# A change to a kernel

A Trainium2 kernel in Tile for eight cores. Each change is traced through the code before it is run; then its result is given, and at the end why.

## The inputs

From the reference program:

~~~python
kernel_name = 'mk_macaron_d1_jaxref_r8_78276a'
~~~

The reference program's inputs, by name, type and shape, before any split over the cores:

~~~text
L0_attn_hidden_states: bfloat16 [8, 512, 128]
L0_attn_Wq: bfloat16 [128, 128]
L0_attn_Wk: bfloat16 [128, 128]
L0_attn_Wv: bfloat16 [128, 128]
L0_attn_Wg: bfloat16 [128, 128]
L0_attn_Wo: bfloat16 [128, 128]
L0_attn_lepe_w: bfloat16 [128, 1, 5]
L0_attn_lepe_b: bfloat16 [128]
L0_ffn_shared_gate: bfloat16 [256, 128]
L0_ffn_shared_up: bfloat16 [256, 128]
L0_ffn_shared_down: bfloat16 [128, 256]
L0_ffn_gate_w: bfloat16 [8, 128, 256]
L0_ffn_up_w: bfloat16 [8, 128, 256]
L0_ffn_down_w: bfloat16 [8, 256, 128]
L0_ffn_router_w: bfloat16 [8, 128]
L0_ffn_routing_bias: bfloat16 [8]
~~~

## The kernel

This version passes the check below. Lines that stand in the diff are not repeated here, as marked.

~~~python
import numpy as np
import ml_dtypes
from concourse import mybir, bass
B16 = mybir.dt.bfloat16
F32 = mybir.dt.float32
U32 = mybir.dt.uint32
ALU = mybir.AluOpType
ACTF = mybir.ActivationFunctionType
DEP = mybir.DependencyInfo(mybir.DependencyClass.NoSync, mybir.DependencyReason.DATA)
NT = 4
EPS = 1e-5
W8 = 136
def input_shard_spec():
    return {"L0_attn_hidden_states": (("core_a", "core_b", "hbm"), None, None)}
def _tables():
    p = np.arange(128)
    inv = 1.0 / 10000.0 ** (np.arange(0, 16, 2, dtype=np.float64) / 16)
    s = 4 * p[None, :] + np.arange(NT)[:, None]
    d = p % 16
    ang = s[None] * inv[d % 8][:, None, None]
    sgn = np.where(d < 8, -1.0, 1.0)[:, None, None]
    qt = np.stack([0.25 * np.cos(ang), 0.25 * sgn * np.sin(ang)], axis=1).reshape(128, 1024)
    sk = 4 * p[:, None] + np.arange(NT)[None, :]
    dk = np.arange(16)
    angk = sk[:, :, None] * inv[dk % 8][None, None, :]
    sg = np.where(dk < 8, -1.0, 1.0)
    kt = np.stack([np.cos(angk), np.sin(angk) * sg], axis=2).reshape(128, NT * 32)
    mask = (p[:, None] // 16 == p[None, :] // 16).astype(np.float64)
# ... lines 29 to 35 stand in the diff
    out = outs[0]
    big_np, id_np, tie_np = _tables()
    big_d = nc.inline_tensor(big_np, name="big_tab")
    id_d = nc.inline_tensor(id_np, name="id_tab")
    tie_d = nc.inline_tensor(tie_np, name="tie_tab")
    A = {k[len("L0_attn_"):]: v for k, v in ins.items() if k.startswith("L0_attn_")}
    Fi = {k[len("L0_ffn_"):]: v for k, v in ins.items() if k.startswith("L0_ffn_")}
    with (
        tc.sbuf_pool(name="cst", bufs=1) as cst,
        tc.sbuf_pool(name="act", bufs=1) as act,
        tc.sbuf_pool(name="wrk", bufs=3) as wrk,
        tc.psum_pool(name="ps", bufs=1) as ps,
    ):
# ... lines 49 to 80 stand in the diff
        kt = big[:, 1024:1152].rearrange("p (j t d) -> p j t d", j=NT, t=2)
# ... lines 82 to 135 stand in the diff
            xn = act.tile([128, n, 128], B16, name="xn" + nm)
            tp = misc([128, n, 128], B16, "tp" + nm)
            for j in range(n):
                nc.vector.tensor_scalar(
                    out=xn[:, j, :], in0=xs[:, j, :], scalar1=mv[:, j, 0:1], scalar2=rstd[:, j:j + 1],
# ... lines 141 to 195 stand in the diff
                    rd = [sd[:, c, :] for c in range(2)]
                    xu = xh
                else:
                    lg = [gw[:, e, :].rearrange("h (p c) -> h c p", c=2)[:, c, :] for c in range(2)]
# ... lines 200 to 214 stand in the diff
                    nc.tensor.matmul(g[:, c, :], lhsT=lg[c], rhs=xh, start=True, stop=True)
                s = wrk.tile([128, 2, 256], B16, tag="s", bufs=12, name="s")
                nc.scalar.activation(out=s[:], in_=g[:], func=ACTF.Silu)
                u = ps.tile([128, 2, 256], F32, tag="u", bufs=2, name="u")
# ... lines 219 to 375 stand in the diff
        def mid2():
            attn_conv(1)
            attn_back(1)
            ln3(1)
# ... lines 380 to 395 stand in the diff
~~~

## The check

Each version is built for the chip and then run in the instruction-level simulator with its race detector on. The run must end, and the outputs must be finite and agree with the reference within bounds. A version can fail by a data race, a semaphore race, a deadlock, NaN or inf, wrong values, a read of memory that it has not written, or a refusal by the build. The simulator fills memory that was never written with NaN and refuses most reads of bytes that still belong to an earlier tile. Tile gives a tile its slot at its first write; tiles of one tag take their slots in the order in which the code first writes them, while other ready work may be reordered; a deadlock over slots is found when the kernel is built.

## Change 1, to the kernel above

~~~diff
--- before.py
+++ after.py
@@ -29,7 +29,7 @@
     mask8 = (p[:, None] // 16 == np.arange(8)[None, :]).astype(np.float64)
     big = np.concatenate([qt, kt, mask, mask8], axis=1).astype(ml_dtypes.bfloat16)
     ident = np.eye(128).astype(ml_dtypes.bfloat16)
-    tie = np.tile(1.0 - np.arange(8) * 2.0 ** -22, (128, 1)).astype(np.float32)
+    tie = np.tile(-1e-6 * np.arange(1, 9), (2, 1)).astype(ml_dtypes.bfloat16)
     return big, ident, tie
 def kernel(tc, ins, outs):
     nc = tc.nc
@@ -49,32 +49,34 @@
         def misc(shape, dt, name):
             return ps.tile(shape, dt, tag="m", bufs=2, name=name)
         x0 = cst.tile([128, NT, 128], B16, name="x0")
-        nc.sync.dma_start(out=x0[:], in_=A["hidden_states"][0].rearrange("(p j) d -> p j d", j=NT))
+        xv = A["hidden_states"][0].rearrange("(p j) d -> p j d", j=NT)
+        nc.sync.dma_start(out=x0[:], in_=xv)
         ident = cst.tile([128, 128], B16, name="ident")
         nc.scalar.dma_start(out=ident[:], in_=id_d[:, :])
+        r_r = cst.tile([8, 128], B16, name="r_r")
+        nc.sync.dma_start(out=r_r[:], in_=Fi["router_w"][:, :])
         sg_r = cst.tile([128, 2, 128], B16, name="sg_r")
-        nc.sync.dma_start(out=sg_r[:], in_=Fi["shared_gate"][:, :].rearrange("(p c) h -> p c h", c=2))
+        nc.scalar.dma_start(out=sg_r[:], in_=Fi["shared_gate"][:, :].rearrange("(p c) h -> p c h", c=2))
         su_r = cst.tile([128, 2, 128], B16, name="su_r")
         nc.scalar.dma_start(out=su_r[:], in_=Fi["shared_up"][:, :].rearrange("(p c) h -> p c h", c=2))
-        sd_r = cst.tile([128, 256], B16, name="sd_r")
-        nc.sync.dma_start(out=sd_r[:], in_=Fi["shared_down"][:, :])
-        r_r = cst.tile([8, 128], B16, name="r_r")
-        nc.gpsimd.dma_start(out=r_r[:], in_=Fi["router_w"][:, :])
+        bt = cst.tile([2, 8], B16, name="bt")
+        nc.gpsimd.dma_start(out=bt[:], in_=tie_d[:, :])
+        nc.gpsimd.dma_start(out=bt[0:1, :], in_=Fi["routing_bias"][:].unsqueeze(0))
         bias_b = cst.tile([128, 8], B16, name="bias_b")
         nc.gpsimd.dma_start(out=bias_b[:], in_=Fi["routing_bias"][:].unsqueeze(0).to_broadcast([128, 8]))
-        tie = cst.tile([128, 8], F32, name="tie")
-        nc.gpsimd.dma_start(out=tie[:], in_=tie_d[:, :])
         gw = cst.tile([128, 8, 256], B16, name="gw")
         uw = cst.tile([128, 8, 256], B16, name="uw")
         dw = cst.tile([128, 8, 256], B16, name="dw")
+        sd_r = cst.tile([128, 256], B16, name="sd_r")
         for lo, hi in ((0, 2), (2, 8)):
             nc.sync.dma_start(out=gw[:, lo:hi, :], in_=Fi["gate_w"][lo:hi].rearrange("e h i -> h e i"))
+            if lo == 0:
+                nc.sync.dma_start(out=sd_r[:], in_=Fi["shared_down"][:, :])
             nc.sync.dma_start(out=uw[:, lo:hi, :], in_=Fi["up_w"][lo:hi].rearrange("e h i -> h e i"))
             nc.sync.dma_start(out=dw[:, lo:hi, :], in_=Fi["down_w"][lo:hi].rearrange("e (p c) h -> p e (c h)", c=2))
-        wr = {}
-        for n in ("Wk", "Wv", "Wg", "Wq", "Wo"):
-            wr[n] = cst.tile([128, 128], B16, name="r" + n)
-            nc.sync.dma_start(out=wr[n][:], in_=A[n][:, :])
+        wr = cst.tile([128, 5, 128], B16, name="wr")
+        for i, n in enumerate(("Wk", "Wv", "Wg", "Wq", "Wo")):
+            nc.sync.dma_start(out=wr[:, i, :], in_=A[n][:, :])
         big = cst.tile([128, 1024 + 128 + W8], B16, name="big")
         nc.sync.dma_start(out=big[:], in_=big_d[:, :])
         qt = big[:, 0:1024].rearrange("p (t j s) -> p t j s", t=2, j=NT)
@@ -82,54 +84,41 @@
         mask = big[:, 1152:1152 + W8]
         lw = cst.tile([128, 5], B16, name="lw")
         nc.gpsimd.dma_start(out=lw[:], in_=A["lepe_w"][:, 0, :])
-        lbr = cst.tile([1, 128], B16, name="lbr")
-        nc.gpsimd.dma_start(out=lbr[:], in_=A["lepe_b"][:].unsqueeze(0))
+        lbb = cst.tile([128, 1], B16, name="lbb")
+        nc.gpsimd.dma_start(out=lbb[:], in_=A["lepe_b"][:].unsqueeze(1))
         nhalf = cst.tile([128, NT], F32, name="nhalf")
         nc.gpsimd.memset(nhalf[:], -0.5)
-        ones = cst.tile([128, 1], B16, name="ones")
-        nc.gpsimd.memset(ones[:], 1.0)
-        row1 = cst.tile([1, 128], B16, name="row1")
+        onec = cst.tile([128, 1], B16, name="onec")
+        nc.gpsimd.memset(onec[:], 1.0 / 128.0)
+        row1 = cst.tile([2, 128], B16, name="row1")
         nc.gpsimd.memset(row1[:], 1.0)
-        vrow = cst.tile([1, W8], B16, name="vrow")
-        nc.gpsimd.memset(vrow[:, 128:W8], 512.0)
+        c512 = cst.tile([1, 8], B16, name="c512")
+        nc.gpsimd.memset(c512[:], 512.0)
         xp = act.tile([128, NT, 130], B16, name="xp")
         nc.gpsimd.memset(xp[:, :, 0:1], 0.0)
         nc.gpsimd.memset(xp[:, :, 129:130], 0.0)
-        vg = act.tile([128, NT, 2, W8], B16, name="vg")
-        nc.gpsimd.memset(vg[:, :, 0, 128:W8], 1.0)
+        lb = cst.tile([128, 1], F32, name="lb")
+        nc.gpsimd.tensor_copy(out=lb[:], in_=lbb[:])
         tps = misc([128, 8, 128], B16, "tps")
         for c in range(2):
             nc.tensor.transpose(tps[:, c, :], sg_r[:, c, :], ident[:])
             nc.tensor.transpose(tps[:, 2 + c, :], su_r[:, c, :], ident[:])
+        for c in range(2):
             nc.tensor.transpose(tps[:, 4 + c, :], sd_r[:].rearrange("h (p c) -> h c p", c=2)[:, c, :], ident[:])
         sgu = cst.tile([128, 4, 128], B16, name="sgu")
         nc.scalar.activation(out=sgu[:], in_=tps[:, 0:4, :], func=ACTF.Copy)
         sd = cst.tile([128, 2, 128], B16, name="sd")
         nc.scalar.activation(out=sd[:], in_=tps[:, 4:6, :], func=ACTF.Copy, scale=0.5)
-        rsum = cst.tile([8, 1], F32, name="rsum")
-        nc.vector.reduce_sum(out=rsum[:], in_=r_r[:], axis=mybir.AxisListType.X)
-        rmean = cst.tile([8, 1], F32, name="rmean")
-        nc.vector.tensor_scalar(out=rmean[:], in0=rsum[:], scalar1=1.0 / 128.0, scalar2=None, op0=ALU.mult)
-        rc = cst.tile([8, 128], F32, name="rc")
-        nc.vector.tensor_scalar(out=rc[:], in0=r_r[:], scalar1=rmean[:, 0:1], scalar2=None, op0=ALU.subtract)
-        rch = cst.tile([8, 2, 128], B16, name="rch")
-        nc.vector.tensor_copy(out=rch[:, 0, :], in_=rc[:])
-        nc.vector.tensor_tensor(out=rch[:, 1, :], in0=rc[:], in1=rch[:, 0, :], op=ALU.subtract)
-        tpr = misc([128, 3, 8], B16, "tpr")
-        nc.tensor.transpose(tpr[:, 0, :], rch[:, 0, :], ident[0:8, 0:8])
-        nc.tensor.transpose(tpr[:, 1, :], rch[:, 1, :], ident[0:8, 0:8])
-        nc.tensor.transpose(tpr[:, 2, :], r_r[:], ident[0:8, 0:8])
-        rT = cst.tile([128, 3, 8], B16, name="rT")
-        nc.vector.tensor_copy(out=rT[:], in_=tpr[:])
         def stats(xs, nm, n):
             st = act.tile([128, n, 6], F32, name="st" + nm)
             mv = act.tile([128, n, 2], F32, name="mv" + nm)
             for j in range(n):
                 nc.vector.bn_stats(out=st[:, j, :], in_=xs[:, j, :])
+            for j in range(n):
                 nc.vector.bn_aggr(out=mv[:, j, :], in_=st[:, j, :])
             rstd = act.tile([128, n], F32, name="rs" + nm)
             ve = act.tile([128, n], F32, name="ve" + nm)
-            nc.gpsimd.tensor_scalar(out=ve[:], in0=mv[:, :, 1], scalar1=EPS, scalar2=None, op0=ALU.add)
+            nc.vector.tensor_scalar(out=ve[:], in0=mv[:, :, 1], scalar1=EPS, scalar2=None, op0=ALU.add)
             nc.gpsimd.tensor_tensor(out=rstd[:], in0=ve[:], in1=nhalf[:, 0:n], op=ALU.pow)
             return mv, rstd
         def norm_t(xs, mv, rstd, nm, n, dst):
@@ -141,55 +130,51 @@
                     op0=ALU.subtract, op1=ALU.mult)
                 nc.tensor.transpose(tp[:, j, :], xn[:, j, :], ident[:])
             nc.scalar.activation(out=dst, in_=tp[:], func=ACTF.Copy)
-        def routing(lg, rstd, nm, s):
-            l = act.tile([128, 2, 8], F32, name="l" + nm)
-            bb = bias_b[:].unsqueeze(1).to_broadcast([128, 2, 8])
-            if rstd is not None:
-                nc.vector.tensor_tensor(out=l[:], in0=lg, in1=rstd.unsqueeze(2).to_broadcast([128, 2, 8]), op=ALU.mult)
-                nc.vector.tensor_tensor(out=l[:], in0=l[:], in1=bb, op=ALU.add)
-            else:
-                nc.vector.tensor_tensor(out=l[:], in0=lg, in1=bb, op=ALU.add)
+        def routing(l, nm, dma):
             lz = act.tile([128, 2, 8], F32, name="lz" + nm)
-            nc.vector.tensor_scalar(out=lz[:], in0=l[:], scalar1=1e-20, scalar2=None, op0=ALU.add)
+            nc.vector.tensor_scalar(out=lz[:], in0=l, scalar1=1e-20, scalar2=None, op0=ALU.add)
             sl = act.tile([128, 2, 8], F32, name="sl" + nm)
             nc.scalar.activation(out=sl[:], in_=lz[:], func=ACTF.Silu)
             rl = act.tile([128, 2, 8], F32, name="rl" + nm)
             nc.vector.reciprocal(rl[:], lz[:])
-            rt = act.tile([128, 2, 8], F32, name="rt" + nm)
-            nc.vector.tensor_tensor(out=rt[:], in0=rl[:], in1=tie[:].unsqueeze(1).to_broadcast([128, 2, 8]), op=ALU.mult)
-            key = act.tile([128, 2, 8], F32, name="key" + nm)
-            nc.vector.tensor_tensor(out=key[:], in0=sl[:], in1=rt[:], op=ALU.mult)
             m8 = act.tile([128, 2, 8], F32, name="m8" + nm)
             for j in range(2):
-                nc.vector.max(out=m8[:, j, :], in_=key[:, j, :])
-            sel = act.tile([128, 2, 8], F32, name="sel" + nm)
-            nc.vector.tensor_tensor(out=sel[:], in0=key[:], in1=m8[:, :, 1:2].to_broadcast([128, 2, 8]), op=ALU.is_ge)
-            den = act.tile([128, 2, 1], F32, name="den" + nm)
-            nc.vector.scalar_tensor_tensor(out=den[:], in0=m8[:, :, 0:1], scalar=1e-37, in1=m8[:, :, 1:2], op0=ALU.max, op1=ALU.add)
-            rden = act.tile([128, 2, 1], F32, name="rden" + nm)
+                nc.vector.max(out=m8[:, j, :], in_=lz[:, j, :])
+            rs = act.tile([128, 2, 8], F32, name="rs_" + nm)
+            for j in range(2):
+                nc.vector.scalar_tensor_tensor(
+                    out=rs[:, j, :], in0=lz[:, j, :], scalar=m8[:, j, 1:2], in1=rl[:, j, :], op0=ALU.is_ge, op1=ALU.mult)
+            pm = act.tile([128, 2, 8], F32, name="pm" + nm)
+            nc.vector.tensor_tensor(out=pm[:], in0=rs[:], in1=sl[:], op=ALU.mult)
+            den = act.tile([128, 2], F32, name="den" + nm)
+            nc.vector.reduce_sum(out=den[:], in_=pm[:], axis=mybir.AxisListType.X)
+            rden = act.tile([128, 2], F32, name="rden" + nm)
             nc.vector.reciprocal(rden[:], den[:])
-            sk = act.tile([128, 2, 8], F32, name="sk" + nm)
-            nc.vector.tensor_tensor(out=sk[:], in0=sel[:], in1=key[:], op=ALU.mult)
             wv = act.tile([128, 2, 8], B16, name="wv" + nm)
             nc.vector.scalar_tensor_tensor(
-                out=wv[:], in0=sk[:], scalar=0.5, in1=rden[:].to_broadcast([128, 2, 8]), op0=ALU.mult, op1=ALU.mult)
-            return wv
-        ORDER = [-1, 0, 1, 2, 3, 4, 5, 6, 7]
-        def ffn(xh, wv, nm, mid=None):
-            acc = ps.tile([128, 2, 128], F32, tag="acc", bufs=1, name="acc" + nm)
-            first = []
-            def down(h, rhs, last):
-                for j in range(2):
-                    for c in range(2):
-                        m = nc.tensor.matmul(
-                            acc[:, j, :], lhsT=h[:, c, j * 128:(j + 1) * 128], rhs=rhs[c],
-                            start=not first, stop=last and c == 1, skip_group_check=True)
-                        if first:
-                            tc.add_manual_dep(m.ins, first[0].ins.name, DEP, reason="bank cleared first")
-                        else:
-                            first.append(m)
+                out=wv[:], in0=pm[:], scalar=0.5, in1=rden[:].unsqueeze(2).to_broadcast([128, 2, 8]), op0=ALU.mult, op1=ALU.mult)
+            if not dma:
+                return wv, None
+            wtp = misc([8, 2, 128], B16, "wtp" + nm)
+            for j in range(2):
+                nc.tensor.transpose(wtp[:, j, :], wv[:, j, :], ident[:])
+            wT = act.tile([8, 2, 128], B16, name="wT" + nm)
+            nc.vector.tensor_copy(out=wT[:], in_=wtp[:])
+            wb = act.tile([128, 8, 256], B16, name="wb" + nm)
+            wsrc = wT[:].rearrange("e j t -> e (j t)")
+            for e in range(8):
+                nc.sync.dma_start(out=wb[:, e, :], in_=wsrc[e:e + 1, :].unsqueeze(1).to_broadcast([1, 128, 256]))
+            return wv, wb
+        def bank_order(m, first):
+            if first:
+                tc.add_manual_dep(m.ins, first[0].ins.name, DEP, reason="bank cleared first")
+            else:
+                first.append(m)
+        def ffn(xh, w, down, mid=None, offload=(3, 6, 8)):
+            wv, wb = w
             pend = None
-            for n, e in enumerate(ORDER):
+            for n in range(9):
+                e = n - 1
                 if e < 0:
                     lg = [sgu[:, c, :] for c in range(2)]
                     lu = [sgu[:, 2 + c, :] for c in range(2)]
@@ -200,15 +185,17 @@
                     lu = [uw[:, e, :].rearrange("h (p c) -> h c p", c=2)[:, c, :] for c in range(2)]
                     rd = [dw[:, e, c * 128:(c + 1) * 128] for c in range(2)]
                     if e % 2 == 0:
-                        wbp = misc([128, 2, 2, 128], F32, "wbp")
-                        for k in range(2):
-                            for j in range(2):
-                                nc.tensor.matmul(wbp[:, k, j, :], lhsT=wv[:, j, e + k:e + k + 1].to_broadcast([128, 128]),
-                                                 rhs=ident[:], start=True, stop=True)
                         xw = wrk.tile([128, 2, 256], B16, tag="xw", bufs=4, name="xw")
-                        nc.vector.tensor_tensor(
-                            out=xw[:], in0=xh.unsqueeze(1).to_broadcast([128, 2, 256]),
-                            in1=wbp[:].rearrange("p k j t -> p k (j t)"), op=ALU.mult)
+                        xb = xh.unsqueeze(1).to_broadcast([128, 2, 256])
+                        if wb is None:
+                            wbp = misc([128, 2, 2, 128], F32, "wbp")
+                            for k in range(2):
+                                for j in range(2):
+                                    nc.tensor.matmul(wbp[:, k, j, :], lhsT=wv[:, j, e + k:e + k + 1].to_broadcast([128, 128]),
+                                                     rhs=ident[:], start=True, stop=True)
+                            nc.vector.tensor_tensor(out=xw[:], in0=xb, in1=wbp[:].rearrange("p k j t -> p k (j t)"), op=ALU.mult)
+                        else:
+                            nc.gpsimd.tensor_tensor(out=xw[:], in0=xb, in1=wb[:, e:e + 2, :], op=ALU.mult)
                     xu = xw[:, e % 2, :]
                 g = ps.tile([128, 2, 256], F32, tag="g", bufs=2, name="g")
                 for c in range(2):
@@ -219,157 +206,245 @@
                 for c in range(2):
                     nc.tensor.matmul(u[:, c, :], lhsT=lu[c], rhs=xu, start=True, stop=True)
                 h = wrk.tile([128, 2, 256], B16, tag="h", bufs=4, name="h")
-                nc.vector.tensor_tensor(out=h[:], in0=u[:], in1=s[:], op=ALU.mult)
+                if n in offload:
+                    uc = wrk.tile([128, 2, 256], B16, tag="uc", bufs=3, name="uc")
+                    nc.scalar.activation(out=uc[:], in_=u[:], func=ACTF.Copy)
+                    nc.gpsimd.tensor_tensor(out=h[:], in0=uc[:], in1=s[:], op=ALU.mult)
+                else:
+                    nc.vector.tensor_tensor(out=h[:], in0=u[:], in1=s[:], op=ALU.mult)
                 if pend is not None:
                     down(*pend, False)
                 pend = (h, rd)
                 if mid is not None and n == 2:
                     mid()
             down(*pend, True)
-            return acc
+        mv1, rstd1 = zip(*[stats(x0[:, 2 * s:2 * s + 2, :], "a%d" % s, 2) for s in range(2)])
+        rsum = cst.tile([8, 1], F32, name="rsum")
+        nc.vector.reduce_sum(out=rsum[:], in_=r_r[:], axis=mybir.AxisListType.X)
+        rmean = cst.tile([8, 1], F32, name="rmean")
+        nc.vector.tensor_scalar(out=rmean[:], in0=rsum[:], scalar1=1.0 / 128.0, scalar2=None, op0=ALU.mult)
+        rc = cst.tile([8, 128], F32, name="rc")
+        nc.vector.tensor_scalar(out=rc[:], in0=r_r[:], scalar1=rmean[:, 0:1], scalar2=None, op0=ALU.subtract)
+        rch = cst.tile([8, 2, 128], B16, name="rch")
+        nc.vector.tensor_copy(out=rch[:, 0, :], in_=rc[:])
+        nc.vector.tensor_tensor(out=rch[:, 1, :], in0=rc[:], in1=rch[:, 0, :], op=ALU.subtract)
+        xnT1 = act.tile([128, NT, 128], B16, name="xnT1")
+        norm_t(x0[:, 0:2, :], mv1[0], rstd1[0], "a0", 2, xnT1[:, 0:2, :])
+        tpr = misc([128, 3, 8], B16, "tpr")
+        nc.tensor.transpose(tpr[:, 0, :], rch[:, 0, :], ident[0:8, 0:8])
+        nc.tensor.transpose(tpr[:, 1, :], rch[:, 1, :], ident[0:8, 0:8])
+        nc.tensor.transpose(tpr[:, 2, :], r_r[:], ident[0:8, 0:8])
+        rT = cst.tile([128, 3, 8], B16, name="rT")
+        nc.vector.tensor_copy(out=rT[:], in_=tpr[:])
         tx = misc([128, NT, 128], B16, "tx")
         for j in range(NT):
             nc.tensor.transpose(tx[:, j, :], x0[:, j, :], ident[:])
         xT0 = act.tile([128, NT, 128], B16, name="xT0")
         nc.scalar.activation(out=xT0[:], in_=tx[:], func=ACTF.Copy)
-        mv1, rstd1 = stats(x0, "a", NT)
-        xnT1 = act.tile([128, NT, 128], B16, name="xnT1")
         lg1 = misc([128, NT, 8], F32, "lg1")
         for j in range(NT):
             for k in range(2):
                 nc.tensor.matmul(lg1[:, j, :], lhsT=xT0[:, j, :], rhs=rT[:, k, :], start=k == 0, stop=k == 1)
-        lgs1 = act.tile([128, NT, 8], F32, name="lgs1")
-        nc.vector.tensor_copy(out=lgs1[:], in_=lg1[:])
-        wbs = [None, None]
-        norm_t(x0[:, 0:2, :], mv1[:, 0:2, :], rstd1[:, 0:2], "a0", 2, xnT1[:, 0:2, :])
-        wbs[0] = routing(lgs1[:, 0:2, :], rstd1[:, 0:2], "a0", 0)
+        btie = cst.tile([128, 8], F32, name="btie")
+        for e in range(8):
+            nc.gpsimd.tensor_scalar(out=btie[:, e:e + 1], in0=bias_b[:, e:e + 1], scalar1=-(e + 1) * 1e-6, scalar2=None, op0=ALU.add)
+        ls1 = act.tile([128, NT, 8], F32, name="ls1")
+        for s in range(2):
+            for j in range(2):
+                nc.vector.scalar_tensor_tensor(out=ls1[:, 2 * s + j, :], in0=lg1[:, 2 * s + j, :], scalar=rstd1[s][:, j:j + 1],
+                                               in1=btie[:], op0=ALU.mult, op1=ALU.add)
+        w1 = [routing(ls1[:, 0:2, :], "a0", False), None]
+        norm_t(x0[:, 2:4, :], mv1[1], rstd1[1], "a1", 2, xnT1[:, 2:4, :])
         def mid1():
-            norm_t(x0[:, 2:4, :], mv1[:, 2:4, :], rstd1[:, 2:4], "a1", 2, xnT1[:, 2:4, :])
-            wbs[1] = routing(lgs1[:, 2:4, :], rstd1[:, 2:4], "a1", 1)
-        x1 = act.tile([128, NT, 128], F32, name="x1")
-        wkvg = cst.tile([128, 4, 128], B16, name="wkvg")
+            w1[1] = routing(ls1[:, 2:4, :], "a1", True)
+        wk3 = cst.tile([128, 3, 128], B16, name="wk3")
         wqq = cst.tile([128, 2, 128], B16, name="wqq")
-        woT = cst.tile([128, 128], B16, name="woT")
+        wgo = cst.tile([128, 2, 128], B16, name="wgo")
         wcv = cst.tile([128, 5, 128], B16, name="wcv")
-        kk = act.tile([128, NT, 2, 128], B16, name="kk")
-        qq = act.tile([128, 2, NT, 128], B16, name="qq")
         def attn_weights():
-            tps2 = misc([128, 8, 128], B16, "tps2")
-            for i, n in enumerate(("Wk", "Wv", "Wg", "Wq", "Wo")):
-                nc.tensor.transpose(tps2[:, i, :], wr[n][:], ident[:])
+            wsum = cst.tile([128, 4], F32, name="wsum")
+            junk = cst.tile([128, 128], B16, name="junk")
+            for i in range(4):
+                nc.scalar.activation(out=junk[:], in_=wr[:, i, :], func=ACTF.Copy, scale=-1.0 / 128.0, accum_out=wsum[:, i:i + 1])
+            wc = cst.tile([128, 4, 128], B16, name="wc")
+            nc.gpsimd.tensor_tensor(out=wc[:], in0=wr[:, 0:4, :], in1=wsum[:].unsqueeze(2).to_broadcast([128, 4, 128]), op=ALU.add)
+            wvt = cst.tile([128, 5, 128], B16, name="wvt")
+            nc.gpsimd.tensor_tensor(out=wvt[:], in0=wc[:, 1, :].unsqueeze(1).to_broadcast([128, 5, 128]),
+                                    in1=lw[:].unsqueeze(2).to_broadcast([128, 5, 128]), op=ALU.mult)
+            tp2 = misc([128, 8, 128], B16, "tp2")
+            for i, (src, k) in enumerate(((wc, 0), (wc, 1), (wc, 2), (wr, 4), (wc, 3))):
+                nc.tensor.transpose(tp2[:, i, :], src[:, k, :], ident[:])
             def swapped(dst, src):
                 d4 = dst.rearrange("p (n t d) -> p n t d", t=2, d=8)
                 s4 = src.rearrange("p (n t d) -> p n t d", t=2, d=8)
                 for t in range(2):
-                    nc.scalar.activation(out=d4[:, :, t, :], in_=s4[:, :, 1 - t, :], func=ACTF.Copy)
-            nc.scalar.activation(out=wkvg[:, 0, :], in_=tps2[:, 0, :], func=ACTF.Copy)
-            swapped(wkvg[:, 1, :], tps2[:, 0, :])
-            nc.scalar.activation(out=wkvg[:, 2:4, :], in_=tps2[:, 1:3, :], func=ACTF.Copy)
-            nc.scalar.activation(out=wqq[:, 0, :], in_=tps2[:, 3, :], func=ACTF.Copy)
-            swapped(wqq[:, 1, :], tps2[:, 3, :])
-            nc.scalar.activation(out=woT[:], in_=tps2[:, 4, :], func=ACTF.Copy)
-            wvt = cst.tile([128, 5, 128], B16, name="wvt")
-            nc.vector.tensor_tensor(out=wvt[:], in0=wr["Wv"][:].unsqueeze(1).to_broadcast([128, 5, 128]),
-                                    in1=lw[:].unsqueeze(2).to_broadcast([128, 5, 128]), op=ALU.mult)
-            tps3 = misc([128, 8, 128], B16, "tps3")
+                    nc.gpsimd.tensor_copy(out=d4[:, :, t, :], in_=s4[:, :, 1 - t, :])
+            nc.scalar.activation(out=wk3[:, 0:3:2, :], in_=tp2[:, 0:2, :], func=ACTF.Copy)
+            nc.scalar.activation(out=wgo[:], in_=tp2[:, 2:4, :], func=ACTF.Copy)
+            nc.scalar.activation(out=wqq[:, 0, :], in_=tp2[:, 4, :], func=ACTF.Copy)
+            swapped(wk3[:, 1, :], wk3[:, 0, :])
+            swapped(wqq[:, 1, :], wqq[:, 0, :])
+            tp3 = misc([128, 8, 128], B16, "tp3")
             for t in range(5):
-                nc.tensor.transpose(tps3[:, t, :], wvt[:, t, :], ident[:])
-            nc.scalar.activation(out=wcv[:], in_=tps3[:, 0:5, :], func=ACTF.Copy)
-        kvs = [None]
+                nc.tensor.transpose(tp3[:, t, :], wvt[:, t, :], ident[:])
+            nc.scalar.activation(out=wcv[:], in_=tp3[:, 0:5, :], func=ACTF.Copy)
+        res = ps.tile([128, NT * 128], F32, tag="acc", bufs=1, name="res")
+        res_first = []
+        def down1(s):
+            rs = res[:, s * 256:(s + 1) * 256]
+            def add_x0():
+                for j in (2 * s, 2 * s + 1):
+                    bank_order(nc.tensor.matmul(res[:, j * 128:(j + 1) * 128], lhsT=x0[:, j, :], rhs=ident[:], start=not res_first,
+                                                stop=False, skip_group_check=True), res_first)
+            def down(h, rd, last):
+                if rd[0].tensor.name == sd[:].tensor.name:
+                    add_x0()
+                for c in range(2):
+                    bank_order(nc.tensor.matmul(rs, lhsT=rd[c], rhs=h[:, c, :], start=not res_first,
+                                                stop=last and c == 1, skip_group_check=True), res_first)
+            return down
+        x1h = act.tile([128, NT * 128], B16, name="x1h")
+        x1l = act.tile([128, NT * 128], B16, name="x1l")
+        kk = act.tile([128, NT, 2, 128], B16, name="kk")
+        vs = act.tile([128, NT, W8], B16, name="vs")
+        sdc = act.tile([128, NT], B16, name="sdc")
+        qq = act.tile([128, 2, NT, 128], B16, name="qq")
+        gT = act.tile([128, NT * 128], B16, name="gT")
+        lgT = act.tile([128, NT * 128], B16, name="lgT")
+        kvs = ps.tile([128, 512], F32, tag="kvs", bufs=1, name="kvs")
         kv_first = []
-        def attn_front(s, acc):
+        def attn_front(s):
+            hs = slice(256 * s, 256 * s + 256)
             sl = slice(2 * s, 2 * s + 2)
-            nc.vector.tensor_tensor(out=x1[:, sl, :], in0=acc[:], in1=x0[:, sl, :], op=ALU.add)
-            mv, rstd = stats(x1[:, sl, :], "b%d" % s, 2)
-            norm_t(x1[:, sl, :], mv, rstd, "b%d" % s, 2, xp[:, sl, 1:129])
-            if s == 0:
-                kvs[0] = ps.tile([128, 512], F32, tag="kvs", bufs=1, name="kvs")
-            kv = kvs[0]
-            for j in (2 * s, 2 * s + 1):
-                pj = misc([128, 4, 128], F32, "pj")
-                nc.tensor.matmul(pj[:], lhsT=xp[:, j, 1:129], rhs=wkvg[:].rearrange("p a d -> p (a d)"), start=True, stop=True)
-                nc.scalar.activation(out=vg[:, j, :, 0:128], in_=pj[:, 2:4, :], func=ACTF.Copy)
+            nc.scalar.activation(out=x1h[:, hs], in_=res[:, hs], func=ACTF.Copy)
+            sq = act.tile([128, 256], B16, name="sq%d" % s)
+            nc.scalar.activation(out=sq[:], in_=res[:, hs], func=ACTF.Square)
+            stp = misc([128, 2, 2], F32, "stp")
+            for jj in range(2):
+                j = 2 * s + jj
+                nc.tensor.matmul(stp[:, jj, 0:1], lhsT=x1h[:, j * 128:(j + 1) * 128], rhs=onec[:], start=True, stop=True)
+                nc.tensor.matmul(stp[:, jj, 1:2], lhsT=sq[:, jj * 128:(jj + 1) * 128], rhs=onec[:], start=True, stop=True)
+            st = act.tile([128, 2, 2], F32, name="stb%d" % s)
+            nc.vector.tensor_copy(out=st[:], in_=stp[:])
+            ve = act.tile([128, 2], F32, name="veb%d" % s)
+            nc.vector.scalar_tensor_tensor(out=ve[:], in0=st[:, :, 0], scalar=-1.0, in1=st[:, :, 0], op0=ALU.mult, op1=ALU.mult)
+            nc.vector.tensor_tensor(out=ve[:], in0=ve[:], in1=st[:, :, 1], op=ALU.add)
+            nc.vector.tensor_scalar(out=ve[:], in0=ve[:], scalar1=0.0, scalar2=EPS, op0=ALU.max, op1=ALU.add)
+            r2 = act.tile([128, 2], F32, name="r2%d" % s)
+            nc.vector.reciprocal(r2[:], ve[:])
+            rr = act.tile([128, 2], F32, name="rr%d" % s)
+            nc.gpsimd.tensor_tensor(out=rr[:], in0=ve[:], in1=nhalf[:, 0:2], op=ALU.pow)
+            nc.gpsimd.tensor_copy(out=vs[:, sl, 128:W8], in_=rr[:].unsqueeze(2).to_broadcast([128, 2, 8]))
+            nc.gpsimd.tensor_tensor(out=sdc[:, sl], in0=ve[:], in1=rr[:], op=ALU.mult)
+            for jj in range(2):
+                j = 2 * s + jj
+                pj = misc([128, 3, 128], F32, "pj")
+                nc.tensor.matmul(pj[:], lhsT=x1h[:, j * 128:(j + 1) * 128], rhs=wk3[:].rearrange("p a d -> p (a d)"), start=True, stop=True)
                 nc.vector.tensor_tensor(
                     out=kk[:, j, :, :].rearrange("p t (n d) -> p t n d", d=16),
                     in0=pj[:, 0:2, :].rearrange("p t (n d) -> p t n d", d=16),
                     in1=kt[:, j, :, :].unsqueeze(2).to_broadcast([128, 2, 8, 16]), op=ALU.mult)
+                nc.scalar.activation(out=vs[:, j, 0:128], in_=pj[:, 2, :], func=ACTF.Copy, scale=r2[:, jj:jj + 1])
+            for j in (2 * s, 2 * s + 1):
                 last = j == NT - 1
                 for t in range(2):
-                    m = nc.tensor.matmul(kv[:, 0:W8], lhsT=kk[:, j, t, :], rhs=vg[:, j, 0, :],
-                                         start=not kv_first, stop=last and t == 1, skip_group_check=True)
-                    if kv_first:
-                        tc.add_manual_dep(m.ins, kv_first[0].ins.name, DEP, reason="bank cleared first")
-                    else:
-                        kv_first.append(m)
-                m = nc.tensor.matmul(kv[0:1, 256:384], lhsT=ones[:], rhs=vg[:, j, 0, 0:128],
-                                     start=False, stop=last, skip_group_check=True)
-                tc.add_manual_dep(m.ins, kv_first[0].ins.name, DEP, reason="bank cleared first")
+                    bank_order(nc.tensor.matmul(kvs[:, 0:W8], lhsT=kk[:, j, t, :], rhs=vs[:, j, :], start=not kv_first,
+                                                stop=last and t == 1, skip_group_check=True), kv_first)
+                bank_order(nc.tensor.matmul(kvs[:, 256:257], lhsT=vs[:, j, 0:128], rhs=sdc[:, j:j + 1], start=False,
+                                            stop=last, skip_group_check=True), kv_first)
+        def attn_q(s):
+            hs = slice(256 * s, 256 * s + 256)
+            sl = slice(2 * s, 2 * s + 2)
+            rb = misc([128, 2, 128], F32, "rb")
+            for jj in range(2):
+                nc.tensor.matmul(rb[:, jj, :], lhsT=vs[:, 2 * s + jj, 128:129].to_broadcast([128, 128]), rhs=ident[:], start=True, stop=True)
+            nc.vector.tensor_tensor(out=xp[:, sl, 1:129], in0=x1h[:, hs].rearrange("p (j t) -> p j t", j=2), in1=rb[:], op=ALU.mult)
             qp = misc([128, 2, 2, 128], F32, "qp")
             for t in range(2):
                 nc.tensor.matmul(qp[:, t, :, :], lhsT=wqq[:, t, :], rhs=xp[:, sl, 1:129], start=True, stop=True)
             nc.vector.tensor_tensor(out=qq[:, :, sl, :], in0=qp[:], in1=qt[:, :, sl, :], op=ALU.mult)
-        lg2 = act.tile([128, NT, 128], B16, name="lg2")
+            gp = misc([128, 2, 128], F32, "gp")
+            nc.tensor.matmul(gp[:], lhsT=wgo[:, 0, :], rhs=xp[:, sl, 1:129], start=True, stop=True)
+            nc.scalar.activation(out=gT[:, hs], in_=gp[:].rearrange("p j t -> p (j t)"), func=ACTF.Copy)
+            nc.vector.tensor_tensor(out=x1l[:, hs], in0=res[:, hs], in1=x1h[:, hs], op=ALU.subtract)
         def attn_conv(s):
+            hs = slice(256 * s, 256 * s + 256)
+            cv = misc([128, 2, 128], F32, "cv")
+            for jj in range(2):
+                for t in range(5):
+                    jn = 2 * s + jj + t - 2
+                    dp = jn // 4
+                    nc.tensor.matmul(cv[:, jj, :], lhsT=wcv[:, t, :], rhs=xp[:, jn % 4, 1 + dp:129 + dp], start=t == 0, stop=t == 4)
+            nc.vector.scalar_tensor_tensor(out=lgT[:, hs], in0=cv[:].rearrange("p j t -> p (j t)"), scalar=lb[:, 0:1],
+                                           in1=gT[:, hs], op0=ALU.add, op1=ALU.mult)
+        kvb = act.tile([128, W8], B16, name="kvb")
+        vcol = act.tile([128, 1], F32, name="vcol")
+        def attn_kv():
+            nc.vector.tensor_tensor(out=kvb[:], in0=kvs[:, 0:W8], in1=mask, op=ALU.mult)
+            nc.scalar.activation(out=vcol[:], in_=kvs[:, 256:257], func=ACTF.Copy)
+        x2 = [None]
+        x2_first = []
+        def attn_back(s):
+            hs = slice(256 * s, 256 * s + 256)
             sl = slice(2 * s, 2 * s + 2)
-            cv = misc([128, 2, 128], F32, "cv")
-            for jj in range(2):
-                j = 2 * s + jj
-                for t in range(5):
-                    jn = j + t - 2
-                    dp = jn // 4
-                    nc.tensor.matmul(cv[:, jj, :], lhsT=xp[:, jn % 4, 1 + dp:129 + dp], rhs=wcv[:, t, :],
-                                     start=t == 0, stop=False)
-                nc.tensor.matmul(cv[:, jj, :], lhsT=row1[:], rhs=lbr[:], start=False, stop=True)
-            nc.vector.tensor_tensor(out=lg2[:, sl, :], in0=cv[:], in1=vg[:, sl, 1, 0:128], op=ALU.mult)
-        kvb = act.tile([128, W8], B16, name="kvb")
-        def attn_kv():
-            nc.vector.tensor_tensor(out=kvb[:], in0=kvs[0][:, 0:W8], in1=mask, op=ALU.mult)
-            nc.scalar.activation(out=vrow[:, 0:128], in_=kvs[0][0:1, 256:384], func=ACTF.Copy)
-        x2 = act.tile([128, NT, 128], F32, name="x2")
-        def attn_back(s):
-            sl = slice(2 * s, 2 * s + 2)
-            nd = misc([128, 2, W8], F32, "nd")
-            for jj in range(2):
-                j = 2 * s + jj
+            dn = misc([128, 2, 8], F32, "dn")
+            for jj in range(2):
                 for t in range(2):
-                    nc.tensor.matmul(nd[:, jj, :], lhsT=qq[:, t, j, :], rhs=kvb[:], start=t == 0, stop=False)
-                nc.tensor.matmul(nd[:, jj, :], lhsT=row1[:], rhs=vrow[:], start=False, stop=True)
-            rd = act.tile([128, 2, 8], F32, name="rdn%d" % s)
-            nc.vector.reciprocal(rd[:], nd[:, :, 128:W8])
-            t1 = act.tile([128, 2, 128], B16, name="t1%d" % s)
-            nc.vector.tensor_tensor(
-                out=t1[:].rearrange("p j (n d) -> p j n d", d=16), in0=nd[:, :, 0:128].rearrange("p j (n d) -> p j n d", d=16),
-                in1=rd[:].unsqueeze(3).to_broadcast([128, 2, 8, 16]), op=ALU.mult)
-            t2 = act.tile([128, 2, 128], B16, name="t2%d" % s)
-            nc.vector.tensor_tensor(out=t2[:], in0=t1[:], in1=vg[:, sl, 1, 0:128], op=ALU.mult)
-            ogp = misc([128, 2, 128], F32, "ogp")
-            for jj in range(2):
-                nc.tensor.matmul(ogp[:, jj, :], lhsT=lg2[:, 2 * s + jj, :], rhs=ident[:], start=True, stop=False)
-                nc.tensor.matmul(ogp[:, jj, :], lhsT=t2[:, jj, :], rhs=ident[:], start=False, stop=True)
-            ogT = act.tile([128, 2, 128], B16, name="ogT%d" % s)
-            nc.scalar.activation(out=ogT[:], in_=ogp[:], func=ACTF.Copy)
-            op = misc([128, 2, 128], F32, "op")
-            for jj in range(2):
-                nc.tensor.matmul(op[:, jj, :], lhsT=ogT[:, jj, :], rhs=woT[:], start=True, stop=True)
-            nc.vector.tensor_tensor(out=x2[:, sl, :], in0=op[:], in1=x1[:, sl, :], op=ALU.add)
+                    nc.tensor.matmul(dn[:, jj, :], lhsT=qq[:, t, 2 * s + jj, :], rhs=kvb[:, 128:W8], start=t == 0, stop=False)
+                nc.tensor.matmul(dn[:, jj, :], lhsT=row1[0:1, :], rhs=c512[:], start=False, stop=True)
+            rd = act.tile([128, 2, 8], B16, name="rdn%d" % s)
+            with nc.allow_low_precision("attention weights in bf16"):
+                nc.vector.reciprocal(rd[:], dn[:])
+            nm = misc([128, 2, 128], F32, "nm")
+            for t in range(2):
+                nc.tensor.matmul(nm[:], lhsT=kvb[:, 0:128], rhs=qq[:, t, sl, :], start=t == 0, stop=t == 1)
+            gn = act.tile([128, 256], B16, name="gn%d" % s)
+            nc.vector.scalar_tensor_tensor(out=gn[:], in0=nm[:].rearrange("p j t -> p (j t)"), scalar=vcol[:, 0:1], in1=gT[:, hs],
+                                           op0=ALU.add, op1=ALU.mult)
+            rbd = misc([128, 2, 128], F32, "rbd")
+            for jj in range(2):
+                nc.tensor.matmul(rbd[:, jj, :], lhsT=rd[:, jj, :].unsqueeze(2).to_broadcast([128, 8, 16]), rhs=ident[:], start=True, stop=True)
+            t2 = act.tile([128, 256], B16, name="t2%d" % s)
+            nc.vector.tensor_tensor(out=t2[:], in0=gn[:], in1=rbd[:].rearrange("p j t -> p (j t)"), op=ALU.mult)
+            if s == 0:
+                x2[0] = ps.tile([128, NT, 128], F32, tag="acc", bufs=1, name="x2")
+            for j in (2 * s, 2 * s + 1):
+                js = slice(128 * j, 128 * j + 128)
+                for lhs, rhs in ((x1h[:, js], ident[:]), (x1l[:, js], ident[:]), (lgT[:, js], wgo[:, 1, :])):
+                    bank_order(nc.tensor.matmul(x2[0][:, j, :], lhsT=lhs, rhs=rhs, start=not x2_first, stop=False,
+                                                skip_group_check=True), x2_first)
+            for jj in range(2):
+                bank_order(nc.tensor.matmul(x2[0][:, 2 * s + jj, :], lhsT=t2[:, jj * 128:(jj + 1) * 128], rhs=wgo[:, 1, :], start=False,
+                                            stop=True, skip_group_check=True), x2_first)
         xnT2 = act.tile([128, NT, 128], B16, name="xnT2")
-        wbs2 = [None, None]
+        w2 = [None, None]
         def ln3(s):
             sl = slice(2 * s, 2 * s + 2)
-            mv, rstd = stats(x2[:, sl, :], "c%d" % s, 2)
-            norm_t(x2[:, sl, :], mv, rstd, "c%d" % s, 2, xnT2[:, sl, :])
+            xs = x2[0][:, sl, :]
+            mv, rstd = stats(xs, "c%d" % s, 2)
+            norm_t(xs, mv, rstd, "c%d" % s, 2, xnT2[:, sl, :])
             lg = misc([128, 2, 8], F32, "lg2")
             for jj in range(2):
-                nc.tensor.matmul(lg[:, jj, :], lhsT=xnT2[:, 2 * s + jj, :], rhs=rT[:, 2, :], start=True, stop=True)
-            wbs2[s] = routing(lg[:], None, "c%d" % s, s)
+                nc.tensor.matmul(lg[:, jj, :], lhsT=xnT2[:, 2 * s + jj, :], rhs=rT[:, 2, :], start=True, stop=False)
+                nc.tensor.matmul(lg[:, jj, :], lhsT=row1[:], rhs=bt[:], start=False, stop=True)
+            w2[s] = routing(lg[:], "c%d" % s, s == 1)
+        def down2(s):
+            def down(h, rd, last):
+                for jj in range(2):
+                    for c in range(2):
+                        bank_order(nc.tensor.matmul(x2[0][:, 2 * s + jj, :], lhsT=h[:, c, jj * 128:(jj + 1) * 128], rhs=rd[c], start=False,
+                                                    stop=last and c == 1, skip_group_check=True), x2_first)
+            return down
         def flat(t, s):
             return t[:, 2 * s:2 * s + 2, :].rearrange("p j t -> p (j t)")
-        acc = ffn(flat(xnT1, 0), wbs[0], "a0", mid1)
+        ffn(flat(xnT1, 0), w1[0], down1(0), mid1)
         attn_weights()
-        attn_front(0, acc)
-        acc = ffn(flat(xnT1, 1), wbs[1], "a1")
-        attn_front(1, acc)
+        attn_front(0)
+        attn_q(0)
+        ffn(flat(xnT1, 1), w1[1], down1(1))
+        attn_front(1)
         attn_kv()
+        attn_q(1)
         attn_conv(0)
         attn_back(0)
         ln3(0)
@@ -380,16 +455,16 @@
         mine = act.tile([128, NT, 128], B16, name="mine")
         every = act.tile([128, 2, 8, 256], B16, name="every")
         ov = out[:, :, :].rearrange("r (p j) d -> p r j d", j=NT)
-        def send(s, acc):
+        def send(s):
             sl = slice(2 * s, 2 * s + 2)
-            nc.vector.tensor_tensor(out=mine[:, sl, :], in0=acc[:], in1=x2[:, sl, :], op=ALU.add)
+            nc.vector.tensor_copy(out=mine[:, sl, :], in_=x2[0][:, sl, :])
             with tc.collective(replica_groups=[list(range(8))], shared_outs=[every[:, s, :, :]], sems=1, stream="s%d" % s) as cc:
                 (recv,) = cc.sems
                 inc = cc.remote_dma_broadcast_einops(
                     every[:, s, :, :], mine[:, sl, :].rearrange("p j d -> p (j d)"), remote_sem=recv, repeat="R p f -> S p R f")
                 cc.wait_inc(recv, inc, acquire=[every[:, s, :, :]])
             nc.sync.dma_start(out=ov[:, :, sl, :].rearrange("p r j d -> p r (j d)"), in_=every[:, s, :, :])
-        acc = ffn(flat(xnT2, 0), wbs2[0], "c0", mid2)
-        send(0, acc)
-        acc = ffn(flat(xnT2, 1), wbs2[1], "c1")
-        send(1, acc)
+        ffn(flat(xnT2, 0), w2[0], down2(0), mid2)
+        send(0)
+        ffn(flat(xnT2, 1), w2[1], down2(1))
+        send(1)
~~~

### Trace

1. The diff, in order:
   - `tie` becomes a bf16 [2,8] row of -1e-6*(e+1).
   - Loads are reordered. `bt` [2,8] takes two gpsimd DMAs, and `wr` becomes one [128,5,128] tile.
   - `lbb`/`lb`, `onec`, `row1` [2,128] and `c512` are new; `vrow`, `vg` and `ones` go.
   - `stats` moves its eps add to VectorE.
   - `routing` selects on logits and may produce `wb` by DMA broadcast.
   - `ffn` takes a `down` callback and offloads some products to ScalarE and GpSimd.
   - `attn_weights` centres the weights.
   - The residual lives in PSUM: `res` (transposed), then `x2`, both under tag `acc`, bufs=1.
   - `attn_front`, `attn_q`, `attn_conv` and `attn_back` work on transposed data. `send` copies `x2`.

2. Do the PSUM banks fit? Tags m 2, g 2, u 2, acc 1 and kvs 1 make 8. `res` is 512*4 = 2048 bytes, `x2` is 4*128*4 = 2048, `pj` is 384*4 = 1536, and `tp2` is 8*128*2 = 2048. Each is at most one bank.

3. Can tag `acc` deadlock? `x2` is first written in `attn_back(0)`. The last reader of `res` is `x1l[:, hs]` in `attn_q(1)`, which the code writes before `attn_back(0)`. It depends on `res`, `x1h` and nothing from `x2`, so the slot is freed.

4. Are the accumulation bits right in `res`? At n=1, `down(*pend, False)` runs with `rd` from `sd`, so `add_x0` fires: j=0 has `start=True` and clears the whole bank, and `res_first` is then non-empty. For s=1 the j=2 matmul has start False. Its columns have clear bits, so it overwrites; expert matmuls then add. The PSUM page of the Trainium skill states exactly that: clear over the bank, then overwrite or add per bit. `bank_order` ties every later matmul to the first. No second `start` occurs.

5. The same for `x2`: j=0 with `x1h` starts, then `x1l`, `lgT`, `t2`. Halves 2 and 3 come in `mid2` at n=2 of the third ffn, after `down2(0)` has already added to half 0; start is False and columns 256-511 are still clear. `ln3` reads `x2` between additions. The bank is shared by PE writes and VectorE reads, which Tile orders within a tensor. This is sound.

6. `kvs`: columns 0:136 and 256:257. The first matmul (j=0,t=0) starts; column 256 has a clear bit and overwrites. j runs 0,1 in `attn_front(0)` and 2,3 in `attn_front(1)`; `attn_kv` reads afterwards.

7. Do multi-group misc tiles clear each other? `dn` for jj=0 runs two t matmuls and the 512 row before jj=1 starts. Both groups wait for the same write of `qq` and the same `kvb`, so no later group is favoured by these operands. In `cv` at j=0, t=0 reads jn=-2, plane 2, `xp[:, 2, 0:128]`, which needs `attn_q(1)`, already written in the code; all five taps are then ready. `lg` in `ln3` is the same with `bt`. An early start in the next group would lose a sum, but PE queue order follows the code here.

8. Is the transposed algebra right? `res` has lhsT=`rd[c]` [inner,d], rhs=`h` [inner,256], giving [d,tok]; `x0[:, j]` against `ident` also gives [d,tok]. Keys are raw: `pj` = x1 Wc. `vs[...,0:128]` = V*r2, so K^T(r2 V) equals the normalised product. `vs[...,128:136]` = rr gives the key sum. `sdc` = ve*rr = 1/rr, so r2 V/rr = rr V gives the value sum. All three match.

9. Is the mean lost? `accum_out` with scale -1/128 gives minus the mean of each weight row; `wc` adds it, so Wc x = W(x - mean). `xp` is x1h*rr, zeros at 0 and 129 remain, and a zero column gives a zero convolution term. Bias is added per output channel by `lb`, after the taps. `wgo[:, 1]` comes from (wr,4) = Wo, uncentred, as needed.

10. Variance is E[x²] - mean² in bf16 products with fp32 sums, clamped by `ALU.max` at 0 then EPS. With the residual near unit spread this is a small error, and neither NaN nor a zero enters `reciprocal`.

11. `routing`: selection on `lz`, sigmoid from `sl*rl`. At l=0 before the tie, the ties make -1e-6, so `rl` is finite. `rs` is 0 outside the top two, `pm` keeps sigmoid, and `den` is their sum. Lower index gets the larger value, as the old factor gave. Logits must be closer than 7e-6 for a different choice.

12. `wb`: `wtp` [8,2,128], copied to `wT`, then eight DMAs send row e to 128 partitions. The source is `[1,128,256]` with a step of 0 in the middle, the destination `wb[:, e, :]` [128,256]. A repeated source is legal by the DMA page of the Trainium skill, and the partition stays in dim 0. Element count agrees at 32768. Would the builder refuse the differing rank? No printed line settles it; the risk stays open.

13. Engine legality: GpSimd operands, among them `uc`, `s`, `wb`, `ve`, `rr`, `wc`, `wk3` and `wqq`, are all SBUF. VectorE instructions pair at most one PSUM tensor: `gn` has `nm` with `gT`, `x1l` has `res` with `x1h`. `rd` in bf16 is wrapped by `allow_low_precision`. The `rbd` weights are `[128,8,16]`, 128 columns with a step of 0; sizes fit the output's 128 partitions.

14. Slots of tag `m`: in `attn_back` the sequence dn, nm, rbd frees dn after `rd` and nm after `gn`; rbd needs only `rd`. In `attn_front`, `stp` frees after `st`, and the ScalarE activation that reads `pj` waits for `r2`, which does not need a slot. `wtp` in `mid1` sits between `wbp` tiles that each drain into `xw`. No circle forms. `uc` has 3 slots and `h` 4, with `down` one trip behind.

15. First writes: `bt` row 1 comes from `tie_d`, row 0 is overwritten by the bias DMA, and Tile orders the pair. Both rows of `row1` are set. `tps` planes 6 and 7 and `tp2` planes 5-7 are never read. `w1[1]` is set in `mid1` and `w2[1]` in `mid2`, before use. `btie` columns are all filled.

16. Forecast: no certain fault emerges. The riskiest new access is the continued accumulation into one bank, read half by half; `bank_order` with `start=not res_first`, and `x2` likewise, closes it. The remaining doubt is a refusal over the broadcast shapes in step 12, then precision. A pass is expected.

Verdict before the run: it passes the check (chance of passing: 71 in 100).

### Result

The version was refused by the build.

~~~text
AssertionError: matmul: the stationary operand (lhsT) lowers to [[16, 128], [1, 8], [0, 16]], which must be a [K, M] pattern with exactly one free dimension (got 3 dims including the partition dim); slice or rearrange lhsT so its free dims merge (the compiler back end: "RHS AP can only have one free dimension")
~~~

## Trying a fix

The message refuses a stationary operand lowered to [[16, 128], [1, 8], [0, 16]]. Only one printed lhsT has that shape: in `attn_back`, `rd[:, jj, :].unsqueeze(2).to_broadcast([128, 8, 16])`. `rd` is [128,2,8], so its partition step is 16; the 8 heads have step 1 and the 16 repeats step 0. Those two free dims cannot merge, and lhsT may have only one. The change added this `rbd` matmul. The other broadcast weights, from `wv` and `vs`, repeat a single column to 128 and keep one free dim. A repair can hold 128 real columns per `jj` in memory. The existing reciprocal can write them by reading `dn` with the step of 0, so no further instruction, PSUM tile or matmul is needed.

~~~diff
--- before.py
+++ after.py
@@ -393,7 +393,7 @@
                     nc.tensor.matmul(dn[:, jj, :], lhsT=qq[:, t, 2 * s + jj, :], rhs=kvb[:, 128:W8], start=t == 0, stop=False)
                 nc.tensor.matmul(dn[:, jj, :], lhsT=row1[0:1, :], rhs=c512[:], start=False, stop=True)
-            rd = act.tile([128, 2, 8], B16, name="rdn%d" % s)
+            rd = act.tile([128, 2, 128], B16, name="rdn%d" % s)
             with nc.allow_low_precision("attention weights in bf16"):
-                nc.vector.reciprocal(rd[:], dn[:])
+                nc.vector.reciprocal(rd[:].rearrange("p j (n d) -> p j n d", d=16), dn[:].unsqueeze(3).to_broadcast([128, 2, 8, 16]))
             nm = misc([128, 2, 128], F32, "nm")
             for t in range(2):
@@ -404,5 +404,5 @@
             rbd = misc([128, 2, 128], F32, "rbd")
             for jj in range(2):
-                nc.tensor.matmul(rbd[:, jj, :], lhsT=rd[:, jj, :].unsqueeze(2).to_broadcast([128, 8, 16]), rhs=ident[:], start=True, stop=True)
+                nc.tensor.matmul(rbd[:, jj, :], lhsT=rd[:, jj, :], rhs=ident[:], start=True, stop=True)
             t2 = act.tile([128, 256], B16, name="t2%d" % s)
             nc.vector.tensor_tensor(out=t2[:], in0=gn[:], in1=rbd[:].rearrange("p j t -> p (j t)"), op=ALU.mult)
~~~

Each `rd[:, jj, :]` is now 128 adjacent bf16 columns, which is one free dim, with every head's value repeated 16 times as before. The tile grows from 32 to 512 bytes per partition, twice, and the values and the slots of tag `m` stay the same. The reciprocal gets a four-dim PSUM input with a step of 0. The larger doubt is a fault that the refusal hid: the later halves of `x2`, a race, or precision. Chance of passing: 62 in 100.

The patched version passed the check.

The pass confirms that the build takes the flat `rd` as weights, that the wider reciprocal may read `dn` with a step of 0, and that no second fault lay hidden from the check; the patched version was not run on a chip. It cures the fault and adds no ordering. It gives up the compact `rd`: the reciprocal writes 256 elements per partition instead of 16. No other printed `lhsT` needs mending.

## Why change 1 failed

Two free dims such as these, of counts 8 and 16, merge only when the outer step equals the inner step times the inner count. For the weights of `rbd` that product is 0*16 = 0, while the outer step is 1, so two free dims remain. The limit of one for a stationary operand comes from the build's message.

Before the change no matmul had such weights. `attn_back` applied the reciprocal on VectorE, through `rd[:].unsqueeze(3).to_broadcast([128, 2, 8, 16])`, an elementwise input for which that limit does not hold.

On a chip. The build refuses this version, so no program exists and nothing reaches a chip.

The trace in hindsight. Step 13 went wrong. It wrote "The `rbd` weights are `[128,8,16]`, 128 columns with a step of 0; sizes fit the output's 128 partitions." It counted elements and never lowered the pattern: the step of 0 covers only the inner 16.

The printed code gave a further contrast in `lg[c]`: `rearrange("h (p c) -> h c p", c=2)[:, c, :]` is strided but leaves one free dim.

Step 12 and the forecast placed the refusal risk on the `wb` DMA shapes. The patched version keeps that DMA and passes, so the build accepts it.

To carry over. When a change feeds a broadcast or rearranged view to a matmul as `lhsT`, write out its [step, count] list and check that the free dims merge into one; the right element count is not enough.
